# Table-granular hand-off of one-hot packs and id spreads, paired MLP units per PSUM bank, and a row-shaped final layer

A Trainium2 kernel in raw Bass, reviewed for correctness before it was run.

## The reference

~~~python
import numpy as np
import jax
import jax.numpy as jnp
def _softmax(x, axis=-1):
    return jax.nn.softmax(x, axis=axis)
def _gelu(x):
    return jax.nn.gelu(x, approximate=True)
def _silu(x):
    return jax.nn.silu(x)
def _sigmoid(x):
    return jax.nn.sigmoid(x)
def _layernorm(x, axis=-1, eps=1e-05):
    m = jnp.mean(x, axis=axis, keepdims=True)
    v = jnp.var(x, axis=axis, keepdims=True)
    return (x - m) / jnp.sqrt(v + eps)
def _scatter_add(tgt, idx, src, axis=0):
    return tgt.at[idx].add(src)
def _segment_sum(src, seg, n):
    return jax.ops.segment_sum(src, seg, n)
kernel_name = 'mk_dlrm_tower_d1_rec_r8_f94310'
def setup_inputs(seed: int=0):
    np.random.seed(seed)
    _w = jnp.asarray
    def _rec_inputs():
        import jax
        import jax.numpy as jnp
        _tk = jax.random.key(seed)
        ids = jnp.stack([jax.random.randint(jax.random.fold_in(_tk, 200 + f), (2048,), 0, v, jnp.int32) for f, v in enumerate([1000, 12500, 12500, 125000, 1000, 1250, 1000, 1000, 1250, 1000, 1000, 1250, 12500, 1250, 1250, 1000, 1250, 1000, 12500, 1000, 12500, 1250, 1000, 1250, 12500, 12500])], axis=1)
        tbl_0 = 0.05 * jax.random.normal(jax.random.fold_in(_tk, 500 + 0), (1000, 128), jnp.float32)
        tbl_1 = 0.05 * jax.random.normal(jax.random.fold_in(_tk, 500 + 1), (12500, 128), jnp.float32)
        tbl_2 = 0.05 * jax.random.normal(jax.random.fold_in(_tk, 500 + 2), (12500, 128), jnp.float32)
        tbl_3 = 0.05 * jax.random.normal(jax.random.fold_in(_tk, 500 + 3), (125000, 128), jnp.float32)
        tbl_4 = 0.05 * jax.random.normal(jax.random.fold_in(_tk, 500 + 4), (1000, 128), jnp.float32)
        tbl_5 = 0.05 * jax.random.normal(jax.random.fold_in(_tk, 500 + 5), (1250, 128), jnp.float32)
        tbl_6 = 0.05 * jax.random.normal(jax.random.fold_in(_tk, 500 + 6), (1000, 128), jnp.float32)
        tbl_7 = 0.05 * jax.random.normal(jax.random.fold_in(_tk, 500 + 7), (1000, 128), jnp.float32)
        tbl_8 = 0.05 * jax.random.normal(jax.random.fold_in(_tk, 500 + 8), (1250, 128), jnp.float32)
        tbl_9 = 0.05 * jax.random.normal(jax.random.fold_in(_tk, 500 + 9), (1000, 128), jnp.float32)
        tbl_10 = 0.05 * jax.random.normal(jax.random.fold_in(_tk, 500 + 10), (1000, 128), jnp.float32)
        tbl_11 = 0.05 * jax.random.normal(jax.random.fold_in(_tk, 500 + 11), (1250, 128), jnp.float32)
        tbl_12 = 0.05 * jax.random.normal(jax.random.fold_in(_tk, 500 + 12), (12500, 128), jnp.float32)
        tbl_13 = 0.05 * jax.random.normal(jax.random.fold_in(_tk, 500 + 13), (1250, 128), jnp.float32)
        tbl_14 = 0.05 * jax.random.normal(jax.random.fold_in(_tk, 500 + 14), (1250, 128), jnp.float32)
        tbl_15 = 0.05 * jax.random.normal(jax.random.fold_in(_tk, 500 + 15), (1000, 128), jnp.float32)
        tbl_16 = 0.05 * jax.random.normal(jax.random.fold_in(_tk, 500 + 16), (1250, 128), jnp.float32)
        tbl_17 = 0.05 * jax.random.normal(jax.random.fold_in(_tk, 500 + 17), (1000, 128), jnp.float32)
        tbl_18 = 0.05 * jax.random.normal(jax.random.fold_in(_tk, 500 + 18), (12500, 128), jnp.float32)
        tbl_19 = 0.05 * jax.random.normal(jax.random.fold_in(_tk, 500 + 19), (1000, 128), jnp.float32)
        tbl_20 = 0.05 * jax.random.normal(jax.random.fold_in(_tk, 500 + 20), (12500, 128), jnp.float32)
        tbl_21 = 0.05 * jax.random.normal(jax.random.fold_in(_tk, 500 + 21), (1250, 128), jnp.float32)
        tbl_22 = 0.05 * jax.random.normal(jax.random.fold_in(_tk, 500 + 22), (1000, 128), jnp.float32)
        tbl_23 = 0.05 * jax.random.normal(jax.random.fold_in(_tk, 500 + 23), (1250, 128), jnp.float32)
        tbl_24 = 0.05 * jax.random.normal(jax.random.fold_in(_tk, 500 + 24), (12500, 128), jnp.float32)
        tbl_25 = 0.05 * jax.random.normal(jax.random.fold_in(_tk, 500 + 25), (12500, 128), jnp.float32)
        _rk = jax.random.fold_in(_tk, 7)
        r_dense_features = -0.000520686 + 1.00062 * jax.random.normal(jax.random.fold_in(_rk, 101), (2048, 128), jnp.float32)
        W_top1 = 0.0405887 * jax.random.normal(jax.random.fold_in(_tk, 801), (607, 512), jnp.float32)
        W_top2 = 0.0441942 * jax.random.normal(jax.random.fold_in(_tk, 802), (512, 256), jnp.float32)
        W_top3 = 0.0625 * jax.random.normal(jax.random.fold_in(_tk, 803), (256, 1), jnp.float32)
        b_top1 = jnp.zeros((512,), jnp.float32)
        b_top2 = jnp.zeros((256,), jnp.float32)
        return (r_dense_features, ids, tbl_0, tbl_1, tbl_2, tbl_3, tbl_4, tbl_5, tbl_6, tbl_7, tbl_8, tbl_9, tbl_10, tbl_11, tbl_12, tbl_13, tbl_14, tbl_15, tbl_16, tbl_17, tbl_18, tbl_19, tbl_20, tbl_21, tbl_22, tbl_23, tbl_24, tbl_25, W_top1, b_top1, W_top2, b_top2, W_top3)
    r_dense_features, ids, tbl_0, tbl_1, tbl_2, tbl_3, tbl_4, tbl_5, tbl_6, tbl_7, tbl_8, tbl_9, tbl_10, tbl_11, tbl_12, tbl_13, tbl_14, tbl_15, tbl_16, tbl_17, tbl_18, tbl_19, tbl_20, tbl_21, tbl_22, tbl_23, tbl_24, tbl_25, W_top1, b_top1, W_top2, b_top2, W_top3 = _rec_inputs()
    def _L0_rec_setup():
        import jax, jax.numpy as jnp
        import numpy as np
        B, F, D = (2048, 26, 128)
        key = jax.random.key(seed)
        k1, k2 = jax.random.split(key)
        dense_features = jax.random.normal(k1, (B, D), dtype=jnp.float32)
        sparse_values = jax.random.normal(k2, (B, F, D), dtype=jnp.float32)
        return {'dense_features': dense_features, 'sparse_values': sparse_values}
    _L0_rec_all = _L0_rec_setup()
    _L0_rec_in = {k: v for k, v in _L0_rec_all.items() if k in ()}
    del _L0_rec_all
    return {'r_dense_features': r_dense_features, 'ids': ids, 'tbl_0': tbl_0, 'tbl_1': tbl_1, 'tbl_2': tbl_2, 'tbl_3': tbl_3, 'tbl_4': tbl_4, 'tbl_5': tbl_5, 'tbl_6': tbl_6, 'tbl_7': tbl_7, 'tbl_8': tbl_8, 'tbl_9': tbl_9, 'tbl_10': tbl_10, 'tbl_11': tbl_11, 'tbl_12': tbl_12, 'tbl_13': tbl_13, 'tbl_14': tbl_14, 'tbl_15': tbl_15, 'tbl_16': tbl_16, 'tbl_17': tbl_17, 'tbl_18': tbl_18, 'tbl_19': tbl_19, 'tbl_20': tbl_20, 'tbl_21': tbl_21, 'tbl_22': tbl_22, 'tbl_23': tbl_23, 'tbl_24': tbl_24, 'tbl_25': tbl_25, 'W_top1': W_top1, 'b_top1': b_top1, 'W_top2': W_top2, 'b_top2': b_top2, 'W_top3': W_top3}
def reference(r_dense_features, ids, tbl_0, tbl_1, tbl_2, tbl_3, tbl_4, tbl_5, tbl_6, tbl_7, tbl_8, tbl_9, tbl_10, tbl_11, tbl_12, tbl_13, tbl_14, tbl_15, tbl_16, tbl_17, tbl_18, tbl_19, tbl_20, tbl_21, tbl_22, tbl_23, tbl_24, tbl_25, W_top1, b_top1, W_top2, b_top2, W_top3):
    import jax
    import jax.numpy as jnp
    def _L0_rec_ref(dense_features, sparse_values):
        import jax, jax.numpy as jnp
        import numpy as np
        B, F, D = (2048, 26, 128)
        sd = jnp.einsum('bfd,bd->bf', sparse_values, dense_features)
        ss = jnp.einsum('bfd,bgd->bfg', sparse_values, sparse_values)
        iu, ju = jnp.triu_indices(F, k=1)
        pairs = ss[:, iu, ju]
        return jnp.concatenate([dense_features, sd, pairs], axis=1)
    e = jnp.stack([tbl_0[ids[:, 0]], tbl_1[ids[:, 1]], tbl_2[ids[:, 2]], tbl_3[ids[:, 3]], tbl_4[ids[:, 4]], tbl_5[ids[:, 5]], tbl_6[ids[:, 6]], tbl_7[ids[:, 7]], tbl_8[ids[:, 8]], tbl_9[ids[:, 9]], tbl_10[ids[:, 10]], tbl_11[ids[:, 11]], tbl_12[ids[:, 12]], tbl_13[ids[:, 13]], tbl_14[ids[:, 14]], tbl_15[ids[:, 15]], tbl_16[ids[:, 16]], tbl_17[ids[:, 17]], tbl_18[ids[:, 18]], tbl_19[ids[:, 19]], tbl_20[ids[:, 20]], tbl_21[ids[:, 21]], tbl_22[ids[:, 22]], tbl_23[ids[:, 23]], tbl_24[ids[:, 24]], tbl_25[ids[:, 25]]], axis=1)
    z = _L0_rec_ref(r_dense_features, e)
    z = z.reshape(z.shape[0], -1)
    h = jnp.concatenate([z, r_dense_features], axis=1)
    h = jnp.maximum(h @ W_top1 + b_top1, 0.0)
    h = jnp.maximum(h @ W_top2 + b_top2, 0.0)
    y = h @ W_top3
    return y
_drawn_inputs = setup_inputs
def setup_inputs(seed=0):
    import zlib
    import numpy as np
    out = dict(_drawn_inputs(seed))
    spreads = {'b_top1': (0.0, 0.1), 'b_top2': (0.0, 0.1)}
    factors = {}
    for name, (base, spread) in spreads.items():
        noise = np.random.default_rng([zlib.crc32(name.encode()), seed]).standard_normal(out[name].shape)
        drawn = base * np.exp(spread * noise) if base else spread * noise
        out[name] = jnp.asarray(drawn.astype(out[name].dtype))
    for name, factor in factors.items():
        out[name] = (out[name] * factor).astype(out[name].dtype)
    return out
~~~

## The kernel before

This version passed the check below.

~~~python
from contextlib import ExitStack
import numpy as np
import concourse.bass as bass
from concourse import mybir
BATCH, FEATS, DIM = 2048, 26, 128
HID1, HID2 = 512, 256
ONEHOT = [4, 6, 7, 9, 10, 15, 17, 19]
VECS = FEATS + 1
PAIRS = VECS * (VECS - 1) // 2
KT = 3
KP = PAIRS // KT
TILES = 16
P = 128
def build(nc, dense_t, ids, ids_t, tables, weights, y):
    fp32, fp32r, fp16, i32 = (mybir.dt.float32, mybir.dt.float32r, mybir.dt.float16, mybir.dt.int32)
    ALU, ACT = mybir.AluOpType, mybir.ActivationFunctionType
    TD, TQ = 2, 4
    DUOS, QUADS = TILES // TD, TILES // TQ
    DS, QS = TD * P, TQ * P
    RP = 125
    GATHERED = [f for f in reversed(range(FEATS)) if f not in ONEHOT]
    NH, NG = len(ONEHOT), len(GATHERED)
    CH = [tables[f].shape[0] // RP for f in ONEHOT]
    CH_AT = [sum(CH[:n]) for n in range(NH)]
    CH_MAX = max(CH)
    assert all(tables[f].shape[0] == RP * c for f, c in zip(ONEHOT, CH)) and NG % 2 == 0
    PER = 4
    PACKS = PER * NH
    PW = CH_MAX // PER
    assert all(c == CH_MAX for c in CH)
    RING = 6
    RAWS, HIGHS = 3, 2
    PARTS = 2
    FG = 2
    GROUPS = NG // FG
    ROWS_RING = 6
    M1, M2 = HID1 // P, HID2 // P
    GC = VECS - 1
    HALF = 16
    BL = 32
    PAD = BL - GC
    W1 = TD
    W2 = W1 + M1
    W3 = W2 + M2
    NW = W3 + 1
    ROWS_IN_A = 15
    ROWS_AFTER = {}
    for j in range(ROWS_IN_A):
        ROWS_AFTER.setdefault(max(j, 31 - 5 * (ROWS_IN_A - 1 - j) // 2), []).append(j)
    ROWS_AFTER_GRAM = {0: [15], 1: [16, 17]}
    TURN_AFTER = {RING - 1: [0, 1, 2], RING + 1: [3]}
    PAIRS_AFTER_GRAM = {2: 0, 3: 1}
    LAYER1_AFTER = {1: (0, 0), 3: (0, 1), 5: (0, 2), 7: (0, 3), 17: (1, 0), 19: (1, 1), 21: (1, 2), 23: (1, 3)}
    LAYER2_AFTER = {9: (0, 0), 11: (0, 1), 25: (1, 0), 27: (1, 1)}
    LAYER3_AFTER = {13: 0, 29: 1}
    PAIRS_AFTER = {14: 2, 15: 3}
    VEC_USES = 2 * GROUPS + 2 * TQ
    def rows_at(q, j):
        return VEC_USES * q + {15: 17, 16: 20, 17: 21}.get(j, j)
    def gram_at(q, t, h):
        return VEC_USES * q + {0: 15, 1: 18, 2: 22, 3: 24}[t] + h
    def place(v):
        return VECS - 1 - v
    def pairs_of(c, n):
        end = PAD + PAIRS - c * (c + 1) // 2
        return slice(end - 1, end - 1 - n if end > n else None, -1)
    ids_v = ids.rearrange("(p t) f -> p t f", t=TILES)
    ctx = ExitStack()
    with ctx:
        def sb(name, shape, dt=fp32):
            return ctx.enter_context(nc.sbuf_tensor(name, shape, dt))
        def bank(name):
            return ctx.enter_context(nc.psum_tensor(name, [P, 512], fp32))
        def sem(name):
            return ctx.enter_context(nc.semaphore(name))
        ids_all = sb("ids_all", [P, TILES, FEATS], i32)
        rows = sb("rows", [P, ROWS_RING, FG, TD, DIM])
        xT = sb("xT", [P, 2, QS])
        vecT = sb("vecT", [P, QS, VECS])
        parts = sb("parts", [RP, PARTS, sum(CH), DIM], fp32r)
        onehot = sb("onehot", [RP, RING, PW, QS], fp32r)
        idsT = sb("idsT", [NH, BATCH], fp16)
        ids_i = vecT[0:NH, :, :].rearrange("n s v -> n (s v)")[:, 0:BATCH].bitcast(i32)
        y_cols = sb("y_cols", [P, TILES])
        pick = sb("pick", [NH, NH, P], fp16)
        row_f = sb("row_f", [RP, CH_MAX])
        row_i = sb("row_i", [RP, CH_MAX], i32)
        ident = sb("ident", [P, P])
        late_len = max(2 * (PAD + PAIRS) + KT * DS + 3 * BL * GC + (M1 + M2) * DS, (RAWS + HIGHS) * CH_MAX * DIM)
        late = sb("late", [P, late_len])
        tables_at = [late[0:RP, n * CH_MAX * DIM:(n + 1) * CH_MAX * DIM] for n in range(RAWS + HIGHS)]
        raw, high = tables_at[:RAWS], tables_at[RAWS:]
        at = 0
        def late_view(n):
            nonlocal at
            at += n
            return late[:, at - n:at]
        pairs = late_view(2 * (PAD + PAIRS)).rearrange("p (t m) -> p t m", t=2)
        pairsT = late_view(KT * DS).rearrange("p (k s) -> p k s", k=KT)
        dots = late_view(2 * BL * GC).rearrange("p (t i c) -> p t i c", t=2, c=GC)
        turned = late_view(GC * BL).rearrange("p (c i) -> p c i", c=GC)
        h1 = late_view(M1 * DS).rearrange("p (m s) -> p m s", m=M1)
        h2 = late_view(M2 * DS).rearrange("p (m s) -> p m s", m=M2)
        w_all = sb("w_all", [P, weights.shape[1] - HID1])
        w1x = w_all[:, 0:HID1]
        w1x2 = h1[:, 0:HID1 // DS, :].rearrange("p m s -> p (m s)")
        w1p = w_all[0:KP, HID1:(1 + KT) * HID1].rearrange("p (k n) -> p k n", k=KT)
        w2_at = (1 + KT) * HID1
        w2_sb = w_all[:, w2_at:w2_at + M1 * HID2].rearrange("p (k n) -> p k n", k=M1)
        small = w2_at + M1 * HID2
        w3_sb = w_all[:, small:small + M2]
        b1_sb = w_all[:, small + M2:small + M2 + M1]
        b2_sb = w_all[:, small + M2 + M1:small + 2 * M2 + M1]
        vec_bank = [bank(f"vec_bank{n}") for n in range(2)]
        work_bank = [bank(f"work_bank{n}") for n in range(2)]
        sum_bank = [bank(f"sum_bank{n}") for n in range(2)]
        id_bank = [bank(f"id_bank{n}") for n in range(2)]
        ids_loaded = sem("ids_loaded")
        ids_t_loaded = sem("ids_t_loaded")
        raw_loaded = [sem(f"raw_loaded{n}") for n in range(RAWS)]
        x_loaded = [sem(f"x_loaded{n}") for n in range(2)]
        weights_loaded, w1x2_loaded = sem("weights_loaded"), sem("w1x2_loaded")
        gathered = [sem(f"gathered{n}") for n in range(ROWS_RING)]
        ones_set, ident_set, pick_set = sem("ones_set"), sem("ident_set"), sem("pick_set")
        rows_numbered, row_f_set = sem("rows_numbered"), sem("row_f_set")
        ids_cast = sem("ids_cast")
        masked, high_set, low_set = sem("masked"), sem("high_set"), sem("low_set")
        w1x_summed = sem("w1x_summed")
        vec_filled, vec_drained = sem("vec_filled"), sem("vec_drained")
        work_filled, work_drained = sem("work_filled"), sem("work_drained")
        sum_drained = sem("sum_drained")
        id_filled = sem("id_filled")
        x_copied = sem("x_copied")
        tile_turned, pairs_set = sem("tile_turned"), sem("pairs_set")
        pack_set, pack_done = sem("pack_set"), sem("pack_done")
        y_stored = sem("y_stored")
        block = ctx.enter_context(nc.Block())
        @block.sync
        def _(sp):
            sp.dma_start(ids_all[:], ids_v).then_inc(ids_loaded, 16)
            sp.dma_start(ids_i, ids_t).then_inc(ids_t_loaded, 16)
            def load_raw(n):
                if n >= RAWS:
                    sp.wait_ge(low_set, n - RAWS + 1)
                src = tables[ONEHOT[n]].rearrange("(p c) d -> p (c d)", c=CH[n])
                dst = raw[n % RAWS][:, 0:CH[n] * DIM]
                sp.dma_start(dst[0:120, :], src[0:120, :]).then_inc(raw_loaded[n % RAWS], 16)
                sp.dma_start(dst[120:RP, :], src[120:RP, :]).then_inc(raw_loaded[n % RAWS], 16)
            def load_x(q):
                if q >= 2:
                    sp.wait_ge(work_filled, NW * (2 * (q - 2) + 1) + W2)
                sp.dma_start(xT[:, q % 2, :], dense_t[:, q * QS:(q + 1) * QS]).then_inc(x_loaded[q % 2], 16)
            for n in range(RAWS):
                load_raw(n)
            load_x(0)
            for n in range(RAWS, NH):
                load_raw(n)
            sp.dma_start(w_all[:], weights[:, HID1:]).then_inc(weights_loaded, 16)
            sp.wait_ge(low_set, NH)
            sp.wait_ge(high_set, NH)
            sp.dma_start(w1x2, weights[:, 0:HID1]).then_inc(w1x2_loaded, 16)
            for q in range(1, QUADS):
                load_x(q)
            sp.wait_ge(work_drained, NW * DUOS)
            sp.dma_start(y.rearrange("(p t) o -> p (t o)", t=TILES), y_cols[:]).then_inc(y_stored, 16)
            sp.wait_ge(y_stored, 16)
        @block.gpsimd
        def _(pool):
            nc.gpsimd.memset(ident[:], 0.0).then_inc(ones_set, 1)
            nc.gpsimd.memset(pick[:], 0.0).then_inc(ones_set, 1)
            nc.gpsimd.iota(row_i[:], pattern=[[1, CH_MAX]], base=0, channel_multiplier=CH_MAX
                           ).then_inc(rows_numbered, 1)
            pool.wait_ge(ones_set, 2)
            nc.gpsimd.affine_select(out=ident[:], in_=ident[:], compare_op=ALU.not_equal, fill=1.0, base=0,
                                    pattern=[[-1, P]], channel_multiplier=1).then_inc(ident_set, 1)
            nc.gpsimd.affine_select(out=pick[:], in_=pick[:], compare_op=ALU.not_equal, fill=1.0, base=0,
                                    pattern=[[-1, NH], [0, P]], channel_multiplier=1).then_inc(pick_set, 1)
            pool.wait_ge(ids_loaded, 16)
            for g in range(DUOS * GROUPS):
                d, j = g // GROUPS, g % GROUPS
                if g >= ROWS_RING:
                    freed = g - ROWS_RING
                    pool.wait_ge(vec_filled, rows_at(freed // (2 * GROUPS), freed % (2 * GROUPS)) + 1)
                for n in range(FG):
                    f = GATHERED[FG * j + n]
                    for t in range(TD):
                        nc.gpsimd.indirect_dma_start(
                            rows[:, g % ROWS_RING, n, t, :], None, tables[f],
                            bass.IndirectOffsetOnAxis(ids_all[:, TD * d + t, f:f + 1], 0)
                        ).then_inc(gathered[g % ROWS_RING], 16)
        @block.vector
        def _(dve):
            dve.wait_ge(rows_numbered, 1)
            nc.vector.tensor_copy(row_f[:], row_i[:]).then_inc(row_f_set, 1)
            def split_table(n):
                size = CH[n] * DIM
                whole, top = raw[n % RAWS][:, 0:size], high[n % HIGHS][:, 0:size]
                dve.wait_ge(raw_loaded[n % RAWS], 32 * (n // RAWS + 1))
                if n >= HIGHS:
                    dve.wait_ge(high_set, n - HIGHS + 1)
                    dve.wait_ge(low_set, n - HIGHS + 1)
                nc.vector.tensor_scalar(top.bitcast(i32), whole.bitcast(i32), -4096, None, ALU.bitwise_and
                                        ).then_inc(masked, 1)
                dve.wait_ge(masked, n + 1)
                low = parts[:, 1, CH_AT[n]:CH_AT[n] + CH[n], :].rearrange("p c d -> p (c d)")
                nc.vector.tensor_tensor(low, whole, top, ALU.subtract).then_inc(low_set, 1)
            def set_pack(q, p):
                n, c0 = p // PER, (p % PER) * PW
                use = PACKS * q + p
                if p % PER == 0:
                    dve.wait_ge(id_filled, NH * q + n + 1)
                if use >= RING:
                    dve.wait_ge(pack_done, use - RING + 1)
                numbers = row_f[:, c0:c0 + PW]
                got = id_bank[(NH * q + n) % 2][0:RP, :]
                nc.vector.tensor_tensor(
                    onehot[:, use % RING, :, :],
                    bass.AP(got.tensor, got.offset, [got.ap[0], [0, PW], [1, QS]]),
                    bass.AP(numbers.tensor, numbers.offset, [numbers.ap[0], [1, PW], [0, QS]]),
                    ALU.is_equal).then_inc(pack_set, 1)
            def turn(q, t):
                tile = TQ * q + t
                dve.wait_ge(vec_drained, gram_at(q, t, 1) + 1)
                if tile:
                    dve.wait_ge(pairs_set, tile)
                nc.vector.transpose(turned.rearrange("p c i -> p (c i)"),
                                    dots[:, tile % 2, :, :].rearrange("p i c -> p c i")).then_inc(tile_turned, 1)
                if tile >= 2:
                    dve.wait_ge(work_filled, NW * ((tile - 2) // TD) + (tile - 2) % TD + 1)
                dve.wait_ge(tile_turned, tile + 1)
                for c in range(GC):
                    last = nc.vector.tensor_copy(pairs[:, tile % 2, pairs_of(c, c + 1)], turned[:, c, 0:c + 1])
                last.then_inc(pairs_set, 1)
            dve.wait_ge(ids_t_loaded, 16)
            nc.vector.tensor_copy(idsT[:], ids_i).then_inc(ids_cast, 1)
            dve.wait_ge(row_f_set, 1)
            dve.wait_ge(ids_cast, 1)
            for n in range(NH):
                split_table(n)
                for p in range(PER * n, PER * (n + 1)):
                    set_pack(0, p)
            dve.wait_ge(weights_loaded, 16)
            dve.wait_ge(w1x2_loaded, 16)
            nc.vector.tensor_tensor(w1x, w1x, w1x2, ALU.add).then_inc(w1x_summed, 1)
            for q in range(1, QUADS):
                for p in range(PACKS):
                    set_pack(q, p)
                    for t in TURN_AFTER.get(p, []):
                        turn(q - 1, t)
            for t in range(TQ):
                turn(QUADS - 1, t)
        @block.scalar
        def _(act):
            def set_high(n):
                act.wait_ge(masked, n + 1)
                nc.scalar.copy(parts[:, 0, CH_AT[n]:CH_AT[n] + CH[n], :].rearrange("p c d -> p (c d)"),
                               high[n % HIGHS][:, 0:CH[n] * DIM]).then_inc(high_set, 1)
            def copy_x(q):
                act.wait_ge(x_loaded[q % 2], 16 * (q // 2 + 1))
                if q:
                    act.wait_ge(vec_filled, gram_at(q - 1, TQ - 1, 1) + 1)
                else:
                    act.wait_ge(ids_cast, 1)
                nc.scalar.copy(vecT[:, :, place(0)], xT[:, q % 2, :]).then_inc(x_copied, 1)
            def drain_sum(q, n):
                use = NH * q + n
                act.wait_ge(pack_done, PER * use + PER)
                nc.scalar.copy(vecT[:, :, place(ONEHOT[n] + 1)], sum_bank[use % 2][:]).then_inc(sum_drained, 1)
            def drain_rows(q, j):
                use, s0 = rows_at(q, j), j // GROUPS * DS
                low, high_place = (place(GATHERED[FG * (j % GROUPS) + n] + 1) for n in range(FG))
                act.wait_ge(vec_filled, use + 1)
                nc.scalar.copy(vecT[:, s0:s0 + DS, low:high_place + 1:high_place - low].rearrange("d s v -> d v s"),
                               vec_bank[use % 2][:].rearrange("d (v s) -> d v s", v=FG)
                               ).then_inc(vec_drained, 1)
            def drain_gram(q, t, h):
                tile, use = TQ * q + t, gram_at(q, t, h)
                if h == 0 and tile >= 2:
                    act.wait_ge(tile_turned, tile - 1)
                act.wait_ge(vec_filled, use + 1)
                nc.scalar.copy(dots[:, tile % 2, h * HALF:(h + 1) * HALF, :],
                               vec_bank[use % 2][:, 0:HALF * GC].rearrange("p (i f) -> p i f", f=GC)
                               ).then_inc(vec_drained, 1)
            def drain_pairs(q, t):
                d, t2 = 2 * q + t // TD, t % TD
                use = NW * d + t2
                act.wait_ge(work_filled, use + 1)
                nc.scalar.copy(pairsT[0:KP, :, t2 * P:(t2 + 1) * P],
                               work_bank[use % 2][0:KP, 0:KT * P].rearrange("m (b s) -> m b s", b=KT)
                               ).then_inc(work_drained, 1)
            def drain_unit(d, at, m, h, b):
                if d == 0 and at == W1 and m == 0:
                    act.wait_ge(weights_loaded, 16)
                use = NW * d + at + m
                act.wait_ge(work_filled, use + 1)
                nc.scalar.activation(h[:, m, :], work_bank[use % 2][:, 0:DS], ACT.Relu,
                                     bias=b[:, m:m + 1]).then_inc(work_drained, 1)
            def drain_y(d):
                use = NW * d + W3
                act.wait_ge(work_filled, use + 1)
                nc.scalar.copy(y_cols[:, TD * d:TD * (d + 1)], work_bank[use % 2][:, 0:TD]).then_inc(work_drained, 1)
            def drain_mlp(q, p):
                if p in PAIRS_AFTER:
                    drain_pairs(q, PAIRS_AFTER[p])
                if p in LAYER1_AFTER:
                    d, m = LAYER1_AFTER[p]
                    drain_unit(2 * q + d, W1, m, h1, b1_sb)
                if p in LAYER2_AFTER:
                    d, m = LAYER2_AFTER[p]
                    drain_unit(2 * q + d, W2, m, h2, b2_sb)
                if p in LAYER3_AFTER:
                    drain_y(2 * q + LAYER3_AFTER[p])
            for n in range(HIGHS):
                set_high(n)
            for q in range(QUADS):
                if q:
                    copy_x(q)
                for p in range(PACKS):
                    if q == 0 and p % PER == 0 and p // PER + HIGHS < NH:
                        set_high(p // PER + HIGHS)
                    if p % PER == PER - 1:
                        drain_sum(q, p // PER)
                    for j in ROWS_AFTER.get(p, []):
                        drain_rows(q, j)
                    if q:
                        drain_mlp(q - 1, p)
                    elif p == 1:
                        copy_x(0)
                for t in range(TQ):
                    for h in range(2):
                        drain_gram(q, t, h)
                    for j in ROWS_AFTER_GRAM.get(t, []):
                        drain_rows(q, j)
                    if t in PAIRS_AFTER_GRAM:
                        drain_pairs(q, PAIRS_AFTER_GRAM[t])
            for p in range(PACKS):
                drain_mlp(QUADS - 1, p)
        @block.tensor
        def _(pe):
            def spread_ids(use):
                q, n = use // NH, use % NH
                if q >= QUADS:
                    return
                if use >= 2:
                    pe.wait_ge(pack_set, PER * (use - 1))
                nc.tensor.matmul(id_bank[use % 2][:], pick[:, n, :],
                                 idsT[:, q * QS:(q + 1) * QS], start=True, stop=True).then_inc(id_filled, 1)
            def lookup(q, p):
                n, c0 = p // PER, (p % PER) * PW
                use, into = PACKS * q + p, NH * q + n
                if q == 0 and p % PER == 0:
                    pe.wait_ge(high_set, n + 1)
                    pe.wait_ge(low_set, n + 1)
                if p % PER == 0 and into >= 2:
                    pe.wait_ge(sum_drained, into - 1)
                pe.wait_ge(pack_set, use + 1)
                for c in range(PW):
                    for part in range(PARTS):
                        last = nc.tensor.matmul(sum_bank[into % 2][:],
                                                parts[:, part, CH_AT[n] + c0 + c, :], onehot[:, use % RING, c, :],
                                                start=(p % PER == 0 and c == 0 and part == 0),
                                                stop=(p % PER == PER - 1 and c == PW - 1 and part == PARTS - 1))
                last.then_inc(pack_done, 1)
            def free_vec(use):
                if use >= 2:
                    pe.wait_ge(vec_drained, use - 1)
            def transpose_rows(q, j):
                use, into = 2 * GROUPS * q + j, rows_at(q, j)
                pe.wait_ge(gathered[use % ROWS_RING], 16 * FG * TD * (use // ROWS_RING + 1))
                free_vec(into)
                for n in range(FG):
                    for t in range(TD):
                        last = nc.tensor.transpose(vec_bank[into % 2][:, (n * TD + t) * P:(n * TD + t + 1) * P],
                                                   rows[:, use % ROWS_RING, n, t, :], ident[:])
                last.then_inc(vec_filled, 1)
            def gram(q, t, h):
                into = gram_at(q, t, h)
                free_vec(into)
                for i in range(HALF):
                    for j in range(4):
                        s = t * P + BL * j + h * HALF + i
                        last = nc.tensor.matmul(vec_bank[into % 2][BL * j:BL * j + GC, i * GC:(i + 1) * GC],
                                                vecT[:, s, 0:GC], vecT[:, s, 1:VECS], start=True, stop=True)
                last.then_inc(vec_filled, 1)
            def free_work(use):
                if use >= 2:
                    pe.wait_ge(work_drained, use - 1)
            def transpose_pairs(q, t):
                d, t2 = 2 * q + t // TD, t % TD
                use = NW * d + t2
                pe.wait_ge(pairs_set, TQ * q + t + 1)
                free_work(use)
                for b in range(KT):
                    last = nc.tensor.transpose(work_bank[use % 2][0:KP, b * P:(b + 1) * P],
                                               pairs[:, t2, PAD + b * KP:PAD + (b + 1) * KP], ident[:])
                last.then_inc(work_filled, 1)
            def layer1(d, m):
                use = NW * d + W1 + m
                free_work(use)
                cols, out = slice(m * P, (m + 1) * P), work_bank[use % 2][:, 0:DS]
                nc.tensor.matmul(out, w1x[:, cols], xT[:, d // 2 % 2, d % 2 * DS:(d % 2 + 1) * DS], start=True, stop=False)
                if m == 0:
                    pe.wait_ge(work_drained, NW * d + W1)
                for b in range(KT):
                    last = nc.tensor.matmul(out, w1p[:, b, cols], pairsT[0:KP, b, :],
                                            start=False, stop=(b == KT - 1))
                last.then_inc(work_filled, 1)
            def layer2(d, m):
                use = NW * d + W2 + m
                free_work(use)
                if m == 0:
                    pe.wait_ge(work_drained, NW * d + W2)
                for b in range(M1):
                    last = nc.tensor.matmul(work_bank[use % 2][:, 0:DS], w2_sb[:, b, m * P:(m + 1) * P],
                                            h1[:, b, :], start=(b == 0), stop=(b == M1 - 1))
                last.then_inc(work_filled, 1)
            def layer3(d):
                use = NW * d + W3
                pe.wait_ge(work_drained, use)
                for t in range(TD):
                    for b in range(M2):
                        last = nc.tensor.matmul(work_bank[use % 2][:, t:t + 1], h2[:, b, t * P:(t + 1) * P],
                                                w3_sb[:, b:b + 1], start=(b == 0), stop=(b == M2 - 1))
                last.then_inc(work_filled, 1)
            def mlp(q, p):
                if p in PAIRS_AFTER:
                    transpose_pairs(q, PAIRS_AFTER[p])
                if p in LAYER1_AFTER:
                    d, m = LAYER1_AFTER[p]
                    layer1(2 * q + d, m)
                if p in LAYER2_AFTER:
                    d, m = LAYER2_AFTER[p]
                    layer2(2 * q + d, m)
                if p in LAYER3_AFTER:
                    layer3(2 * q + LAYER3_AFTER[p])
            pe.wait_ge(pick_set, 1)
            pe.wait_ge(ids_cast, 1)
            spread_ids(0)
            spread_ids(1)
            pe.wait_ge(ident_set, 1)
            for q in range(QUADS):
                if q == 1:
                    pe.wait_ge(w1x_summed, 1)
                for p in range(PACKS):
                    if p % PER == 1:
                        spread_ids(NH * q + p // PER + 2)
                    lookup(q, p)
                    for j in ROWS_AFTER.get(p, []):
                        transpose_rows(q, j)
                    if q:
                        mlp(q - 1, p)
                pe.wait_ge(sum_drained, NH * (q + 1))
                pe.wait_ge(x_copied, q + 1)
                pe.wait_ge(vec_drained, rows_at(q, GROUPS - 1) + 1)
                for t in range(TQ):
                    if t == TD:
                        pe.wait_ge(vec_drained, rows_at(q, 2 * GROUPS - 1) + 1)
                    for h in range(2):
                        gram(q, t, h)
                    for j in ROWS_AFTER_GRAM.get(t, []):
                        transpose_rows(q, j)
                    if t in PAIRS_AFTER_GRAM:
                        transpose_pairs(q, PAIRS_AFTER_GRAM[t])
            for p in range(PACKS):
                mlp(QUADS - 1, p)
def kernel(**inputs):
    import concourse.bacc as bacc
    from concourse.bass_utils import run_bass_kernel_spmd
    nc = bacc.Bacc("TRN2", target_bir_lowering=False, num_devices=1)
    arrays, aps = {}, {}
    def add(name, a):
        a = np.ascontiguousarray(a)
        arrays[f"in_{name}"] = a
        aps[name] = nc.dram_tensor(f"in_{name}", a.shape, mybir.dt.from_np(a.dtype), kind="ExternalInput").ap()
    dense, ids = np.asarray(inputs["r_dense_features"]), np.asarray(inputs["ids"])
    add("dense_t", dense.reshape(P, TILES, DIM).transpose(2, 1, 0).reshape(DIM, BATCH))
    add("ids", ids)
    add("ids_t", ids.reshape(P, TILES, FEATS)[:, :, ONEHOT].transpose(2, 1, 0).reshape(len(ONEHOT), BATCH))
    for f in range(FEATS):
        add(f"tbl_{f}", inputs[f"tbl_{f}"])
    w1, w2, w3 = (np.asarray(inputs[f"W_top{n}"]) for n in (1, 2, 3))
    w1p = np.zeros((P, KT, HID1), w1.dtype)
    w1p[:KP] = w1[P:P + PAIRS].reshape(KT, KP, HID1).transpose(1, 0, 2)
    add("weights", np.concatenate([
        w1[P + PAIRS:P + PAIRS + P], w1[0:P], w1p.reshape(P, KT * HID1),
        w2.reshape(HID1 // P, P, HID2).transpose(1, 0, 2).reshape(P, HID1 // P * HID2),
        w3.reshape(HID2 // P, P).T, np.asarray(inputs["b_top1"]).reshape(HID1 // P, P).T,
        np.asarray(inputs["b_top2"]).reshape(HID2 // P, P).T], axis=1))
    y = nc.dram_tensor("out_y", (BATCH, 1), mybir.dt.float32, kind="ExternalOutput").ap()
    build(nc, aps["dense_t"], aps["ids"], aps["ids_t"], [aps[f"tbl_{f}"] for f in range(FEATS)], aps["weights"], y)
    return run_bass_kernel_spmd(nc, [arrays], core_ids=[0]).results[0]["out_y"]
~~~

## The change

The change cuts semaphore traffic and small instructions. The one-hot ring grows to two whole tables, so the vector engine waits once per table, and the id spread for the table two ahead is issued inside the last lookup of the current one. Two 256-column MLP units now share one PSUM bank with one hand-off per pair. The last layer uses `w3_sb` as the stationary operand and yields a row of 256 outputs, kept in spare partitions of the tensor that holds the transposed ids.

~~~diff
--- before.py
+++ after.py
@@ -27,9 +27,10 @@
     PER = 4
     PACKS = PER * NH
     PW = CH_MAX // PER
     assert all(c == CH_MAX for c in CH)
-    RING = 6
+    AHEAD = 2
+    RING = AHEAD * PER
     RAWS, HIGHS = 3, 2
     PARTS = 2
     FG = 2
     GROUPS = NG // FG
@@ -38,18 +39,19 @@
     GC = VECS - 1
     HALF = 16
     BL = 32
     PAD = BL - GC
+    MB = 512 // DS
     W1 = TD
-    W2 = W1 + M1
-    W3 = W2 + M2
+    W2 = W1 + M1 // MB
+    W3 = W2 + M2 // MB
     NW = W3 + 1
     ROWS_IN_A = 15
     ROWS_AFTER = {}
     for j in range(ROWS_IN_A):
         ROWS_AFTER.setdefault(max(j, 31 - 5 * (ROWS_IN_A - 1 - j) // 2), []).append(j)
     ROWS_AFTER_GRAM = {0: [15], 1: [16, 17]}
-    TURN_AFTER = {RING - 1: [0, 1, 2], RING + 1: [3]}
+    TURN_AFTER = {RING - 1: [0, 1, 2, 3]}
     PAIRS_AFTER_GRAM = {2: 0, 3: 1}
     LAYER1_AFTER = {1: (0, 0), 3: (0, 1), 5: (0, 2), 7: (0, 3), 17: (1, 0), 19: (1, 1), 21: (1, 2), 23: (1, 3)}
     LAYER2_AFTER = {9: (0, 0), 11: (0, 1), 25: (1, 0), 27: (1, 1)}
     LAYER3_AFTER = {13: 0, 29: 1}
@@ -78,11 +80,12 @@
         xT = sb("xT", [P, 2, QS])
         vecT = sb("vecT", [P, QS, VECS])
         parts = sb("parts", [RP, PARTS, sum(CH), DIM], fp32r)
         onehot = sb("onehot", [RP, RING, PW, QS], fp32r)
-        idsT = sb("idsT", [NH, BATCH], fp16)
+        lines = sb("lines", [65, BATCH], fp16)
+        idsT = lines[0:NH, :]
+        y_half = [lines[32 * (h + 1):32 * (h + 1) + 1, :].bitcast(fp32) for h in range(2)]
         ids_i = vecT[0:NH, :, :].rearrange("n s v -> n (s v)")[:, 0:BATCH].bitcast(i32)
-        y_cols = sb("y_cols", [P, TILES])
         pick = sb("pick", [NH, NH, P], fp16)
         row_f = sb("row_f", [RP, CH_MAX])
         row_i = sb("row_i", [RP, CH_MAX], i32)
         ident = sb("ident", [P, P])
@@ -128,12 +131,11 @@
         w1x_summed = sem("w1x_summed")
         vec_filled, vec_drained = sem("vec_filled"), sem("vec_drained")
         work_filled, work_drained = sem("work_filled"), sem("work_drained")
         sum_drained = sem("sum_drained")
-        id_filled = sem("id_filled")
         x_copied = sem("x_copied")
         tile_turned, pairs_set = sem("tile_turned"), sem("pairs_set")
-        pack_set, pack_done = sem("pack_set"), sem("pack_done")
+        pack_set, table_done, ids_spread = sem("pack_set"), sem("table_done"), sem("ids_spread")
         y_stored = sem("y_stored")
         block = ctx.enter_context(nc.Block())
         @block.sync
         def _(sp):
@@ -161,10 +163,12 @@
             sp.dma_start(w1x2, weights[:, 0:HID1]).then_inc(w1x2_loaded, 16)
             for q in range(1, QUADS):
                 load_x(q)
             sp.wait_ge(work_drained, NW * DUOS)
-            sp.dma_start(y.rearrange("(p t) o -> p (t o)", t=TILES), y_cols[:]).then_inc(y_stored, 16)
-            sp.wait_ge(y_stored, 16)
+            for h in range(2):
+                sp.dma_start(y.rearrange("(p h t) o -> h p (t o)", p=P, h=2)[h:h + 1],
+                             y_half[h].rearrange("o (p t) -> o p t", p=P)).then_inc(y_stored, 16)
+            sp.wait_ge(y_stored, 32)
         @block.gpsimd
         def _(pool):
             nc.gpsimd.memset(ident[:], 0.0).then_inc(ones_set, 1)
             nc.gpsimd.memset(pick[:], 0.0).then_inc(ones_set, 1)
@@ -207,11 +211,12 @@
             def set_pack(q, p):
                 n, c0 = p // PER, (p % PER) * PW
                 use = PACKS * q + p
                 if p % PER == 0:
-                    dve.wait_ge(id_filled, NH * q + n + 1)
-                if use >= RING:
-                    dve.wait_ge(pack_done, use - RING + 1)
+                    if NH * q + n < AHEAD:
+                        dve.wait_ge(ids_spread, n + 1)
+                    else:
+                        dve.wait_ge(table_done, NH * q + n - AHEAD + 1)
                 numbers = row_f[:, c0:c0 + PW]
                 got = id_bank[(NH * q + n) % 2][0:RP, :]
                 nc.vector.tensor_tensor(
                     onehot[:, use % RING, :, :],
@@ -263,9 +268,9 @@
                     act.wait_ge(ids_cast, 1)
                 nc.scalar.copy(vecT[:, :, place(0)], xT[:, q % 2, :]).then_inc(x_copied, 1)
             def drain_sum(q, n):
                 use = NH * q + n
-                act.wait_ge(pack_done, PER * use + PER)
+                act.wait_ge(table_done, use + 1)
                 nc.scalar.copy(vecT[:, :, place(ONEHOT[n] + 1)], sum_bank[use % 2][:]).then_inc(sum_drained, 1)
             def drain_rows(q, j):
                 use, s0 = rows_at(q, j), j // GROUPS * DS
                 low, high_place = (place(GATHERED[FG * (j % GROUPS) + n] + 1) for n in range(FG))
@@ -287,28 +292,35 @@
                 act.wait_ge(work_filled, use + 1)
                 nc.scalar.copy(pairsT[0:KP, :, t2 * P:(t2 + 1) * P],
                                work_bank[use % 2][0:KP, 0:KT * P].rearrange("m (b s) -> m b s", b=KT)
                                ).then_inc(work_drained, 1)
-            def drain_unit(d, at, m, h, b):
-                if d == 0 and at == W1 and m == 0:
+            def drain_units(d, at, m, h, b):
+                if d == 0 and at == W1 and m == MB - 1:
                     act.wait_ge(weights_loaded, 16)
-                use = NW * d + at + m
+                use = NW * d + at + m // MB
                 act.wait_ge(work_filled, use + 1)
-                nc.scalar.activation(h[:, m, :], work_bank[use % 2][:, 0:DS], ACT.Relu,
-                                     bias=b[:, m:m + 1]).then_inc(work_drained, 1)
+                for k in range(m - MB + 1, m + 1):
+                    last = nc.scalar.activation(h[:, k, :], work_bank[use % 2][:, k % MB * DS:(k % MB + 1) * DS],
+                                                ACT.Relu, bias=b[:, k:k + 1])
+                last.then_inc(work_drained, 1)
             def drain_y(d):
                 use = NW * d + W3
                 act.wait_ge(work_filled, use + 1)
-                nc.scalar.copy(y_cols[:, TD * d:TD * (d + 1)], work_bank[use % 2][:, 0:TD]).then_inc(work_drained, 1)
+                t0 = TD * d % (TILES // 2)
+                nc.scalar.copy(y_half[2 * d // DUOS].rearrange("o (p t) -> o t p", p=P)[:, t0:t0 + TD, :],
+                               work_bank[use % 2][0:1, 0:DS].rearrange("o (t p) -> o t p", t=TD)
+                               ).then_inc(work_drained, 1)
             def drain_mlp(q, p):
                 if p in PAIRS_AFTER:
                     drain_pairs(q, PAIRS_AFTER[p])
                 if p in LAYER1_AFTER:
                     d, m = LAYER1_AFTER[p]
-                    drain_unit(2 * q + d, W1, m, h1, b1_sb)
+                    if m % MB == MB - 1:
+                        drain_units(2 * q + d, W1, m, h1, b1_sb)
                 if p in LAYER2_AFTER:
                     d, m = LAYER2_AFTER[p]
-                    drain_unit(2 * q + d, W2, m, h2, b2_sb)
+                    if m % MB == MB - 1:
+                        drain_units(2 * q + d, W2, m, h2, b2_sb)
                 if p in LAYER3_AFTER:
                     drain_y(2 * q + LAYER3_AFTER[p])
             for n in range(HIGHS):
                 set_high(n)
@@ -338,14 +350,10 @@
         @block.tensor
         def _(pe):
             def spread_ids(use):
                 q, n = use // NH, use % NH
-                if q >= QUADS:
-                    return
-                if use >= 2:
-                    pe.wait_ge(pack_set, PER * (use - 1))
-                nc.tensor.matmul(id_bank[use % 2][:], pick[:, n, :],
-                                 idsT[:, q * QS:(q + 1) * QS], start=True, stop=True).then_inc(id_filled, 1)
+                return nc.tensor.matmul(id_bank[use % 2][:], pick[:, n, :],
+                                        idsT[:, q * QS:(q + 1) * QS], start=True, stop=True)
             def lookup(q, p):
                 n, c0 = p // PER, (p % PER) * PW
                 use, into = PACKS * q + p, NH * q + n
                 if q == 0 and p % PER == 0:
@@ -353,15 +361,18 @@
                     pe.wait_ge(low_set, n + 1)
                 if p % PER == 0 and into >= 2:
                     pe.wait_ge(sum_drained, into - 1)
                 pe.wait_ge(pack_set, use + 1)
+                if p % PER == PER - 1 and into + AHEAD < NH * QUADS:
+                    spread_ids(into + AHEAD)
                 for c in range(PW):
                     for part in range(PARTS):
                         last = nc.tensor.matmul(sum_bank[into % 2][:],
                                                 parts[:, part, CH_AT[n] + c0 + c, :], onehot[:, use % RING, c, :],
                                                 start=(p % PER == 0 and c == 0 and part == 0),
                                                 stop=(p % PER == PER - 1 and c == PW - 1 and part == PARTS - 1))
-                last.then_inc(pack_done, 1)
+                if p % PER == PER - 1:
+                    last.then_inc(table_done, 1)
             def free_vec(use):
                 if use >= 2:
                     pe.wait_ge(vec_drained, use - 1)
             def transpose_rows(q, j):
@@ -394,34 +405,38 @@
                     last = nc.tensor.transpose(work_bank[use % 2][0:KP, b * P:(b + 1) * P],
                                                pairs[:, t2, PAD + b * KP:PAD + (b + 1) * KP], ident[:])
                 last.then_inc(work_filled, 1)
             def layer1(d, m):
-                use = NW * d + W1 + m
-                free_work(use)
-                cols, out = slice(m * P, (m + 1) * P), work_bank[use % 2][:, 0:DS]
-                nc.tensor.matmul(out, w1x[:, cols], xT[:, d // 2 % 2, d % 2 * DS:(d % 2 + 1) * DS], start=True, stop=False)
+                use, at = NW * d + W1 + m // MB, m % MB * DS
+                if m % MB == 0:
+                    free_work(use)
+                cols, out = slice(m * P, (m + 1) * P), work_bank[use % 2][:, at:at + DS]
+                nc.tensor.matmul(out, w1x[:, cols], xT[:, d // 2 % 2, d % 2 * DS:(d % 2 + 1) * DS],
+                                 start=True, stop=False)
                 if m == 0:
                     pe.wait_ge(work_drained, NW * d + W1)
                 for b in range(KT):
                     last = nc.tensor.matmul(out, w1p[:, b, cols], pairsT[0:KP, b, :],
                                             start=False, stop=(b == KT - 1))
-                last.then_inc(work_filled, 1)
+                if m % MB == MB - 1:
+                    last.then_inc(work_filled, 1)
             def layer2(d, m):
-                use = NW * d + W2 + m
-                free_work(use)
+                use, at = NW * d + W2 + m // MB, m % MB * DS
+                if m % MB == 0:
+                    free_work(use)
                 if m == 0:
                     pe.wait_ge(work_drained, NW * d + W2)
                 for b in range(M1):
-                    last = nc.tensor.matmul(work_bank[use % 2][:, 0:DS], w2_sb[:, b, m * P:(m + 1) * P],
+                    last = nc.tensor.matmul(work_bank[use % 2][:, at:at + DS], w2_sb[:, b, m * P:(m + 1) * P],
                                             h1[:, b, :], start=(b == 0), stop=(b == M1 - 1))
-                last.then_inc(work_filled, 1)
+                if m % MB == MB - 1:
+                    last.then_inc(work_filled, 1)
             def layer3(d):
                 use = NW * d + W3
                 pe.wait_ge(work_drained, use)
-                for t in range(TD):
-                    for b in range(M2):
-                        last = nc.tensor.matmul(work_bank[use % 2][:, t:t + 1], h2[:, b, t * P:(t + 1) * P],
-                                                w3_sb[:, b:b + 1], start=(b == 0), stop=(b == M2 - 1))
+                for b in range(M2):
+                    last = nc.tensor.matmul(work_bank[use % 2][0:1, 0:DS], w3_sb[:, b:b + 1], h2[:, b, :],
+                                            start=(b == 0), stop=(b == M2 - 1))
                 last.then_inc(work_filled, 1)
             def mlp(q, p):
                 if p in PAIRS_AFTER:
                     transpose_pairs(q, PAIRS_AFTER[p])
@@ -434,17 +449,15 @@
                 if p in LAYER3_AFTER:
                     layer3(2 * q + LAYER3_AFTER[p])
             pe.wait_ge(pick_set, 1)
             pe.wait_ge(ids_cast, 1)
-            spread_ids(0)
-            spread_ids(1)
+            for use in range(AHEAD):
+                spread_ids(use).then_inc(ids_spread, 1)
             pe.wait_ge(ident_set, 1)
             for q in range(QUADS):
                 if q == 1:
                     pe.wait_ge(w1x_summed, 1)
                 for p in range(PACKS):
-                    if p % PER == 1:
-                        spread_ids(NH * q + p // PER + 2)
                     lookup(q, p)
                     for j in ROWS_AFTER.get(p, []):
                         transpose_rows(q, j)
                     if q:
~~~

## The check

The check is the build for the chip, then a run in the instruction-level simulator with its race detector on. The run must end, and the outputs must be finite and agree with the reference within bounds. The ways it can end:

A. it passes
B. a data race: two accesses to the same memory (SBUF, PSUM or DRAM) that nothing orders, a PSUM bank conflict among them
C. a semaphore race: a wait that different increments can meet, or an increment or clear that is not ordered with a wait and can change what the wait sees
D. deadlock or hang: instructions wait on each other for ever, whether the build finds the cycle, the simulator stops, or the run times out
E. NaN or inf turns up in an output or on the way
F. wrong values: finite, but they differ from the reference by more than the check allows
G. a read of memory that was never written or still holds another tile's data, or an access out of bounds
H. the build refuses the kernel: no space, an operand or instruction that the hardware rules do not allow, or a check of the builder such as low-precision accumulation
I. the chip stops the program with an error

## The review, before the run

Constants: eight tables of 8 chunks, `PER` 4, `PW` 2, `RING` 8, `MB` 2, `W1`=2, `W2`=4, `W3`=5, `NW`=6.

**One-hot ring.** Table T uses slots 4·(T%2) to 4·(T%2)+3, last read by the lookups of T-2. The wait `table_done >= NH*q+n-AHEAD+1` equals T-1, so tables 0 to T-2 are finished. PE still waits `pack_set >= use+1` before reading.

**id_bank.** `spread_ids(into + AHEAD)` overwrites the bank of table `into`. It follows the `pack_set` wait for that table's fourth pack, so DVE has finished reading. DVE then reads the other bank. The result is published by `table_done` on a later PE matmul, and PE completes in order. Tables 0 and 1 use `ids_spread`. The guard `into + AHEAD < NH * QUADS` stops at table 31.

**Deadlock around the turns.** All four turns now follow pack 7. Packs 0–7 of quad q need at most `table_done >= 8q`, reached in the last lookup of q-1, before the grams. Both id spreads for those packs are also issued by then. DVE therefore reaches `turn(q-1,0)` while PE waits in `transpose_pairs`. Turn 2 needs tile 0's pairs transposed and turn 3 needs tile 1's; PE does both without needing pack 8.

In quad 0, `set_high(n+2)` at p=4n needs table n-1 done. PE gets there with row drains that ACT has already issued.

**Work banks.** Uses per duo are pairs 0 and 1, layer 1 as 2 and 3, layer 2 as 4, layer 3 as 5. PE fills them and ACT drains them in that order. Total drains are 6·8 = 48, matching `NW * DUOS`.
- `free_work` is skipped on the odd unit, which stays in the same undrained bank.
- The second unit's `start=True` clears written-bits over the bank. The Trainium skill's PSUM page says data is kept, and the first unit's group is already closed.
- Layer 2 waits for four drains and layer 3 for five. `load_x` waits for `NW*d+W2`, the end of layer 1.
- `drain_units` increments only on the second activation. ACT is in order, and DVE's `turn` already relies on the same pattern.
- The bias wait still fires, because the first call has m = `MB-1`.

**Output layout.** `drain_y` writes element p·8+t of half d//4, with t0 = 2d%8. The store maps half h, p, t to row 16p+8h+t, the order of `ids_v`. All 1024 words of each half are written before the store. The two stores share `y_stored`, but the only wait is for the full 32. Their DRAM runs interleave without overlapping.

**Shared tensor `lines`.** Ids occupy partitions 0–7; outputs occupy 32 and 64, both quadrant starts. PE reads and ACT writes never touch the same bytes. The two unordered `raw` DMAs into disjoint partitions already passed the race detector.

**Layer 3 operands.** `w3_sb[:, b:b+1]` is [128,1] and `h2[:, b, :]` is [128,256], giving [1,256]. Contraction and sample order are right. The arithmetic is otherwise unchanged.

**SBUF, the least trusted place.** Bytes per partition:
- `ids_all` 1664, `rows` 12288, `xT` 4096, `vecT` 55296
- `parts` 65536, `onehot` 32768, `lines` 4096, `pick` 2048
- `row_f` and `row_i` 64, `ident` 512, `late` 22056, `w_all` 12320

The sum is 212744. The Trainium skill's SBUF page leaves about 208 KiB, or 212992, after the descriptor scratch. The margin is at most 248 bytes, and less if tensors are padded to 32 bytes. It fits, provided nothing else reserves more than that. Smaller build doubts are the widening `bitcast` from fp16 to fp32 and an ACT copy from partition 0 to partition 32 or 64.

Chances: A 0.85, B 0.03, C 0.01, D 0.02, E 0.005, F 0.015, G 0.01, H 0.055, I 0.005.

Forecast: A

## The result

The version passed the check. It also gave the right result on a Trainium2 chip.

## Why

The version passed and was also right on a chip, so no order below failed in those runs; that each suffices is argued from the code. Each slip named is read from the code and was not run.

**One-hot ring and id banks.** DVE now waits once per table, `dve.wait_ge(table_done, NH * q + n - AHEAD + 1)`. For table T this is T-1, so tables 0 to T-2 are finished. Table T-2 was the last reader of the four slots that T refills, because `RING = AHEAD * PER`.

The same count covers the id spread. `spread_ids(into + AHEAD)` has no increment of its own, but it precedes the matmul that raises `table_done`, and PE completes in order. It also stands after `pe.wait_ge(pack_set, use + 1)` at the table's fourth pack, so DVE has finished with that bank. Dropping the `+ 1`, or spreading before that wait, would let one engine overwrite what the other still reads.

**The turns.** The last four packs before `TURN_AFTER = {RING - 1: [0, 1, 2, 3]}` belong to table 8q+1, whose wait is `table_done >= 8q`. PE meets that in the last lookup of quad q-1, before its grams.

A key of `RING` would close a cycle. In DVE's order `set_pack(q, 8)`, waiting for `table_done >= 8q+1`, would then precede `turn(q-1, 0)`. In PE's order `transpose_pairs(q-1, 0)`, waiting for that turn, precedes the lookups of quad q. Each would wait for the other.

**Two units in one bank.** In `layer1` and `layer2`, `work_filled` rises only when `m % MB == MB - 1`, so ACT does not read the bank while PE writes its second half. Raising it after the first unit could put an ACT read and a PE write in one bank together.

The second unit's `start=True` clears written-bits, not data, and the first unit's group has already stopped. No other user of that bank comes between the two calls. Had the two groups been interleaved, the first partial sum would have been overwritten.

Counts follow the derived constants: 2 + 2 + 1 + 1 = 6 = `NW` per duo, and 48 for `NW * DUOS`. `load_x` and `turn` take `NW` and `W2` by name, so they moved with the change.

**Output row.** `drain_y` puts tile 2d+t at half `2*d//DUOS`, word 8p + (2d+t) % 8. The store sends half h, p, t to row 16p+8h+t, the order in which `dense_t` and `ids` were laid out. Swapping p and t in `drain_y` alone would give finite but misplaced values.

**Space.** By the code's shapes the tensors take 212744 bytes per partition. A separate full-height row tensor of 4096 bytes would have passed the 212992 that the review counted. `lines` avoids this by using spare partitions of the id tensor.

**Not settled.** The result does not show the builder's exact padding, nor which waits are needed beyond sufficing. For example, `weights_loaded` in `drain_units` may already follow from `w1x_summed` through PE.

## On a chip

A chip run was made here and was right, but one right run does not cover every overlap of the engines: the Trainium skill's TensorE page says the PE clock's warm-up point varies from run to run. That the waits hold at any speed rests on the code's counts, not on that run.

## The review in hindsight

The forecast was right. The deciding steps were the counts: "The wait `table_done >= NH*q+n-AHEAD+1` equals T-1", the fact that the spread "follows the `pack_set` wait for that table's fourth pack", and the check that packs 0–7 need at most `table_done >= 8q`. Together they closed the ring, the id banks and the possible deadlock with lines of code.

The place it trusted least, SBUF space, was worked out from every shape and came out just under the limit. The build accepted it.

Two arguments were thinner than the rest. For the single increment after two activations it said "ACT is in order, and DVE's `turn` already relies on the same pattern"; the second half is evidence from another engine, and the first, the in-order queue of ACT, is the part that carries. For the shared bank it named the closed group, but not that delaying `work_filled` to the odd unit is what keeps ACT out of the bank while PE writes its second half.

## What to carry to other kernels

When per-item semaphores are merged into one per group, recount what the single wait now has to cover: the ring slots, the PSUM bank and any producer that lost its own increment. When two results share a PSUM bank and quadrant, check that the first accumulation group has closed before the second begins with `start=True`, and that the reader is signalled only after the last write or that the later write waits for the read. When work is moved later in one engine's order, check that nothing placed ahead of it waits on an engine that is waiting for that work.
